# A change to a kernel

A Trainium2 kernel in raw Bass. Each change is traced through the code before it is run; then its result is given, and at the end why.

## The inputs

The reference program's inputs, by name, type and shape:

~~~text
L0_attn_x: float32 [1, 2048, 128]
L0_attn_W_disp: float32 [128, 256]
L0_attn_W_val: float32 [128, 128]
L0_attn_rel_pos_emb: float32 [64, 16]
L0_attn_W_strain: float32 [16, 16]
L0_attn_W_pos: float32 [16, 16]
L0_attn_W_bond: float32 [16, 1]
L0_attn_W_dmg: float32 [16, 16]
L0_attn_b_dmg: float32 [16]
L0_attn_W_dmg_out: float32 [16, 1]
L0_attn_b_dmg_out: float32 [1]
L0_attn_W_cproj: float32 [128, 128]
L0_ffn_m1: float32 [128, 64]
L0_ffn_m2: float32 [64, 8, 64]
L0_ffn_mb: float32 [8, 64]
L0_ffn_w1: float32 [128, 8, 64]
L0_ffn_w2: float32 [64, 8, 128]
L0_ffn_b2: float32 [128]
L1_attn_in_proj_w: float32 [512, 128]
L1_attn_out_proj_w: float32 [128, 256]
L1_attn_conv_w_f: float32 [256, 4]
L1_attn_conv_b_f: float32 [256]
L1_attn_x_proj_w_f: float32 [40, 256]
L1_attn_dt_proj_w_f: float32 [256, 8]
L1_attn_dt_proj_b_f: float32 [256]
L1_attn_A_log_f: float32 [256, 16]
L1_attn_D_f: float32 [256]
L1_attn_conv_w_r: float32 [256, 4]
L1_attn_conv_b_r: float32 [256]
L1_attn_x_proj_w_r: float32 [40, 256]
L1_attn_dt_proj_w_r: float32 [256, 8]
L1_attn_dt_proj_b_r: float32 [256]
L1_attn_A_log_r: float32 [256, 16]
L1_attn_D_r: float32 [256]
L1_ffn_Wg: float32 [128, 128]
L1_ffn_bg: float32 [128]
L1_ffn_We: float32 [8, 128, 128]
L1_ffn_be: float32 [8, 128]
L2_attn_in_proj_w: float32 [384, 128]
L2_attn_in_proj_b: float32 [384]
L2_attn_out_proj_w: float32 [128, 128]
L2_attn_out_proj_b: float32 [128]
L2_attn_Qp_w: float32 [64, 128]
L2_attn_Qp_b: float32 [64]
L2_attn_Kp_w: float32 [64, 128]
L2_attn_Kp_b: float32 [64]
L2_attn_Vp_w: float32 [128, 128]
L2_attn_Vp_b: float32 [128]
L2_attn_lam: float32 []
L2_attn_ff1_w: float32 [512, 128]
L2_attn_ff1_b: float32 [512]
L2_attn_ff2_w: float32 [128, 512]
L2_attn_ff2_b: float32 [128]
L2_attn_ln1_g: float32 [128]
L2_attn_ln1_b: float32 [128]
L2_attn_ln2_g: float32 [128]
L2_attn_ln2_b: float32 [128]
L2_ffn_w1_w: float32 [512, 128]
L2_ffn_w1_s: float32 [512]
L2_ffn_w2_w: float32 [512, 128]
L2_ffn_w2_s: float32 [512]
L2_ffn_h1_w: float32 [512, 512]
L2_ffn_h1_s: float32 [512]
L2_ffn_h2_w: float32 [512, 512]
L2_ffn_h2_s: float32 [512]
L2_ffn_w3_w: float32 [128, 512]
L2_ffn_w3_s: float32 [128]
L3_attn_w_qkv: float32 [384, 128]
L3_attn_w_o: float32 [128, 128]
L3_ffn_w_gate: int32 [384, 128]
L3_ffn_w_up: int32 [384, 128]
L3_ffn_w_down: int32 [128, 384]
~~~

## The kernel

This version passes the check below. Parts that the changes do not touch are left out, as marked.

~~~python
from contextlib import ExitStack
import concourse.bass as bass
from concourse import mybir
P = 128
T = 2048
TB = T // P
C = 128
CH = 512
NCH = T // CH
F32 = mybir.dt.float32
BF16 = mybir.dt.bfloat16
I32 = mybir.dt.int32
# ... lines 13 to 18 left out
        self.eng, self.sem, self.n, self.base = eng, sem, 0, 0
# ... lines 20 to 23 left out
    def enter(self, i, per, first=0):
# ... lines 25 to 29 left out
class Room:
    def __init__(self, nc, ctx, tag):
        self.nc, self.ctx, self.tag = nc, ctx, tag
    def sb(self, name, shape, dt=F32):
        return self.ctx.enter_context(self.nc.sbuf_tensor(f"{self.tag}_{name}", shape, dt))
    def sem(self, name):
        return self.ctx.enter_context(self.nc.semaphore(f"{self.tag}_{name}"))
class Shared:
    pass
def setup_shared(nc, ctx, g, x_dram):
# ... lines 40 to 45 left out
    g.ps = ctx.enter_context(nc.psum_tensor("ps", [P, 8 * CH], F32))
    x_loaded, zeroed, ready = r.sem("x_loaded"), r.sem("ident_zeroed"), r.sem("consts_ready")
    with nc.Block() as block:
        @block.sync
        def _(sp):
            sp.dma_start(g.X[:, :, :], x_dram.rearrange("a (b p) c -> p (a b) c", p=P)).then_inc(x_loaded, 16)
            sp.wait_ge(x_loaded, 16)
        @block.gpsimd
        def _(pool):
            pool.memset(g.ident[:, :], 0.0).then_inc(zeroed, 1)
            pool.wait_ge(zeroed, 1)
            pool.affine_select(out=g.ident[:, :], in_=g.ident[:, :], compare_op=ALU.not_equal, fill=1.0,
                               base=0, pattern=[[-1, P]], channel_multiplier=1).then_inc(ready, 1)
        @block.vector
        def _(dve):
            dve.memset(g.ones[:, :], 1.0).then_inc(ready, 1)
            dve.memset(g.eps[:, :], 1.0e-5).then_inc(ready, 1)
def layernorm_transpose(nc, g, tag, load=None, src=None, affine=None, natural=None, transposed=True):
    src = g.X if src is None else src
    with ExitStack() as ctx:
# ... lines 66 to 70 left out
        rs = r.sb("rstd", [P, TB])
# ... lines 72 to 80 left out
            def _(sp):
                if load is not None:
                    n = load(sp, loads)
                    sp.wait_ge(loads, 16 * n)
# ... lines 85 to 116 left out
            def _(act):
                act.wait_ge(var_ready, 1)
                act.activation(sd[:, :], ve[:, :], ACT.Sqrt).then_inc(std_ready, 1)
                act.wait_ge(scale_ready, 1)
                for b in range(1, TB, 2):
                    act.activation(xn[:, b, :], src[:, b, :], ACT.Identity, bias=nm[:, b:b + 1], scale=rs[:, b:b + 1]).then_inc(norm_act, 1)
                for q in range(0, NCH if transposed else 0, 2):
                    act.wait_ge(tr_ready, q + 1)
                    act.copy(g.hT[:, q * CH:(q + 1) * CH], g.ps[:, q * CH:(q + 1) * CH]).then_inc(ht_ready, 1)
            @block.tensor
            def _(pe):
                for b in range(TB if transposed else 0):
                    pe.wait_ge(norm_ready if b % 2 == 0 or affine is not None else norm_act, b // 2 + 1 if affine is None else TB // 2)
                    last = pe.transpose(g.ps[:, b * P:(b + 1) * P], xn[:, b, :], g.ident[:, :])
                    if b % 4 == 3:
                        last.then_inc(tr_ready, 1)
def bond_attention(nc, g, I):
    NH, HS, BD, W = 16, 8, 16, 64
    HH = P // BD
    PAD = W
    UB = 2 * W
    NPH = 2 * NCH
    GPP = W // 16
    TPG = 8
    TPP = GPP * TPG
    NT = NPH * TPP
    ND, NP_, NBT = 4, 4, 4
# ... lines 144 to 146 left out
    with ExitStack() as ctx:
        r = Room(nc, ctx, "l0a")
        A = r.sb("A", [P, 2, 2, PAD + T])
        atb = r.sb("a_of_t", [P, 2, CH])
        wbs = r.sb("reducers", [P, 2, 4, 32])
        wc4 = r.sb("wcomb", [C, 2, 2, P])
        wv = r.sb("wv", [C, C])
        wc = r.sb("wc", [C, C])
# ... lines 155 to 160 stand in the diff
        band = nc.dram_tensor("l0a_band", [2, 4, P, UB * HH], F32, kind="Internal").ap()
        band_zeroed = r.sem("band_zeroed")
        with ExitStack() as ctx2:
            r2 = Room(nc, ctx2, "l0w")
            wd = r2.sb("wd", [C, 2 * P])
            wdT = r2.sb("wdT", [P, 2, C])
            wrep = r2.sb("wrep", [P, 2, BD])
# ... lines 168 to 197 left out
                def _(dve):
                    dve.memset(zero[:, :], 0.0).then_inc(zr, 1)
                    dve.memset(wbs[:, :, :, :], 0.0)
                    dve.memset(A[:, :, :, 0:PAD], 0.0)
                    dve.memset(V[:, :, :, HS:HS + 1], 1.0)
                    dve.memset(VS[:, :, :, HS:HS + 1], 1.0)
                    dve.memset(VS[0:W, 0, :, 0:HS], 0.0)
                @block.gpsimd
                def _(pool):
                    pool.memset(bm[:, :], 1.0).then_inc(sel, 1)
                    pool.wait_ge(sel, 1)
                    pool.affine_select(out=bm[:, :], in_=bm[:, :], compare_op=ALU.is_ge, fill=0.0, base=0,
                                       pattern=[[-BD, HH]], channel_multiplier=1).then_inc(sel, 1)
                    pool.wait_ge(sel, 2)
                    pool.affine_select(out=bm[:, :], in_=bm[:, :], compare_op=ALU.is_ge, fill=0.0, base=BD - 1,
                                       pattern=[[BD, HH]], channel_multiplier=-1)
                @block.sync
                def _(sp):
                    sp.wait_ge(zr, 1)
                    for par in range(2):
                        for b in range(4):
                            sp.dma_start(band[par, b], zero[:, :]).then_inc(band_zeroed, 16)
# ... lines 220 to 222 left out
            with nc.Block() as block:
# ... lines 224 to 238 left out
                def _(dve):
                    for k in range(2):
                        dve.tensor_tensor(wblk[:, k, :].rearrange("p (h c) -> p h c", c=BD),
                                          wrep[:, k, :].unsqueeze(1).broadcast_to([P, HH, BD]),
                                          bm[:, :].unsqueeze(2).broadcast_to([P, HH, BD]), ALU.mult)
                    dve.tensor_copy(wposr[:, :, :], wpos[:, :].unsqueeze(1).broadcast_to([BD, HH, BD])).then_inc(built, 1)
                    dve.wait_ge(tr_ps, 1)
                    dve.tensor_copy(wdT[:, :, :].rearrange("p h c -> p (h c)"), g.ps[:, 0:2 * P]).then_inc(tr_sb, 1)
                    for k in range(2):
# ... lines 248 to 253 stand in the diff
                    dve.tensor_copy(wc4[:, :, :, :].rearrange("c a b m -> c (a b m)"), g.ps[:, CH:2 * CH])
        dd = r.sb("diff_dve", [P, ND, 4, CH])
        dp = r.sb("diff_pool", [P, NP_, 4, CH])
        th = r.sb("tanh", [P, 2, CH])
        L = r.sb("logits", [P, 2 * GPP, CH])
# ... lines 259 to 263 left out
        OT = r.sb("oT", [C, CH])
        rs = r.sb("inverse_sums", [P, 4, HH])
        diff_dve, diff_pool = r.sem("diff_dve"), r.sem("diff_pool")
        gelu_done, reduced = r.sem("gelu_done"), r.sem("reduced")
        tanh_done, logit_done = r.sem("tanh_done"), r.sem("logit_done")
        at_ready, atb_ready = r.sem("a_of_t_in_psum"), r.sem("a_of_t_in_sbuf")
        filled, emptied = r.sem("ring_filled"), r.sem("ring_emptied")
# ... lines 271 to 277 left out
        def use(*key):
            return uses.setdefault(key, len(uses))
# ... lines 280 to 289 left out
        def window(s):
            p, q, hf, dg, k, n = place(s)
            first = A[:, hf, k, q * CH + 16 * dg + n + 1:q * CH + 16 * dg + n + 2]
            return bass.AP(first.tensor, first.offset, [list(first.ap[0]), [4, 4], [1, CH]])
        with nc.Block() as block:
            @block.tensor
            def _(pe):
# ... lines 297 to 327 left out
                def values(p, i):
                    q, hf = divmod(p, 2)
# ... lines 330 to 354 left out
                def tail(w, off):
                    q, hf = divmod(w, 2)
# ... lines 357 to 376 left out
                for s in range(NT):
                    p, q, hf, dg, k, n = place(s)
# ... lines 379 to 391 left out
            def _(dve):
                def a_copy(q, hf, k):
                    u = use("a", q, hf, k)
                    dve.wait_ge(filled, u + 1)
                    dve.tensor_copy(A[:, hf, k, PAD + q * CH:PAD + (q + 1) * CH], bank(RING[u % len(RING)])).then_inc(emptied, 1)
                def values_copy(q, shifted):
# ... lines 398 to 400 left out
                    if shifted and q == 0:
                        dve.tensor_copy(VS[:, 1:4, :, 0:HS], src[:, 1:4, :, :])
                        dve.tensor_copy(VS[W:P, 0, :, 0:HS], src[W:P, 0, :, :]).then_inc(emptied, 1)
                    else:
                        dve.tensor_copy((VS if shifted else V)[:, 4 * q:4 * q + 4, :, 0:HS], src).then_inc(emptied, 1)
# ... lines 406 to 421 stand in the diff
                        dve.wait_ge(filled, use("l", p - 2, LB - 1) + 1)
                    dve.wait_ge(tanh_done, gi + 1)
                    dve.wait_ge(reduced, TPG * (gi + 1))
                    dve.scalar_tensor_tensor(L[:, gi % (2 * GPP), :], th[:, gi % 2, :], -5.0, bank(3), ALU.mult,
                                             ALU.add).then_inc(logit_done, 1)
                def subtract_max(p, b):
                    u = use("l", p, b)
# ... lines 429 to 438 left out
                    dve.tensor_tensor(E[:, b, :, :], raw_l, mx[:, b, :].unsqueeze(1).broadcast_to([P, W, HH]),
                                      ALU.subtract).then_inc(emptied, 1)
# ... lines 441 to 446 left out
                def normalise(p):
                    q, hf = divmod(p, 2)
# ... lines 449 to 454 left out
                    dve.tensor_tensor(O[:, :, hf * W:(hf + 1) * W].rearrange("p b (h e) -> p b h e", e=HS), vp[:, :, :, 0:HS],
                                      rs[:, :, :].unsqueeze(3).broadcast_to([P, 4, HH, HS]), ALU.mult).then_inc(o_done, 1)
# ... lines 457 to 465 left out
                def tail(w, off):
                    q, hf = divmod(w, 2)
                    if off % TPG == 5 and 0 < w * GPP + off // TPG <= NT // TPG:
                        logits(w * GPP + off // TPG - 1)
                    if w >= 2 and 4 <= off < 12:
                        band_copy(w - 2, off - 4)
                    if 1 <= w <= NPH and 13 <= off <= 16:
                        subtract_max(w - 1, off - 13)
                    if w >= 2 and off == 16:
                        normalise(w - 2)
                    if w >= 2 and off == 22 and hf == 1:
                        o_copy(q - 1)
# ... lines 478 to 485 stand in the diff
                    if w >= 2 and off == 28 and hf == 1:
# ... lines 487 to 493 stand in the diff
                        a_of_t(p)
                    tail(p, s % TPP)
# ... lines 496 to 498 left out
                    if s % TPP == D_AT[0]:
# ... lines 500 to 511 left out
            def _(pool):
                for s in range(NT):
                    p, q, hf, dg, k, n = place(s)
# ... lines 515 to 521 left out
                    if s % TPP == 0:
                        pool.wait_ge(atb_ready, p + 1)
                    if i >= NP_:
                        pool.wait_ge(reduced, (i - NP_) // NP_ * TPG + i % NP_ + 1)
                    pool.tensor_tensor(out, window(s), atb[:, p % 2, :].unsqueeze(1).broadcast_to([P, 4, CH]),
                                       ALU.subtract).then_inc(diff_pool, 1)
            @block.scalar
            def _(act):
# ... lines 530 to 537 stand in the diff
                        gi = s // TPG
                        act.wait_ge(reduced, TPG * gi + 4)
                        if gi >= 2:
                            act.wait_ge(logit_done, gi - 1)
                        act.activation(th[:, gi % 2, :], bank(2), ACT.Tanh, bias=hb[:, :], scale=0.5).then_inc(tanh_done, 1)
# ... lines 543 to 651 left out
            def _(act):
                act.wait_ge(lr_ps, 1)
                act.copy(lr[0:DL, :], g.ps[0:DL, 0:T]).then_inc(lr_sb, 1)
                for b in range(TB):
                    act.wait_ge(tr, b + 1)
                    if b >= 2:
                        act.wait_ge(yps, b - 1)
                    act.copy(midT[:, b % 2, :], g.ps[:, (4 + b % 2) * CH:(5 + b % 2) * CH]).then_inc(mt, 1)
# ... lines 660 to 696 left out
def mamba(nc, g, I):
    DI, NS, KW, R = 256, 16, 4, 8
    HV = DI // P
# ... lines 700 to 702 left out
    with ExitStack() as ctx:
# ... lines 704 to 711 left out
        Al = r.sb("A", [P, 2, HV, NS])
# ... lines 713 to 749 left out
                def _(sp):
                    for i in range(2):
                        sp.wait_ge(bccp, i + 1)
                        sp.dma_start(bcd[i], x3[0:NB, :]).then_inc(stored, 16)
                    sp.wait_ge(stored, 32)
# ... lines 755 to 844 left out
        SPG = NS * HV
# ... lines 846 to 848 left out
        with ExitStack() as ctx2:
            r2 = Room(nc, ctx2, "l1s")
# ... lines 851 to 859 left out
            def place(m):
                gr, rest = divmod(m, SPG)
                n, h = divmod(rest, HV)
                i, half = ((0, 0), (0, 1), (1, 1), (1, 0))[gr]
# ... lines 864 to 866 left out
            with nc.Block() as block:
                @block.sync
                def _(sp):
                    for k in range(M // HV):
                        gr, i, half, n, h = place(HV * k)
# ... lines 872 to 879 left out
                def _(pool):
                    for m in range(M):
                        gr, i, half, n, h = place(m)
                        k = m // HV
                        pool.wait_ge(b_loaded[k % NBS], 16 * (k // NBS + 1))
                        if m >= NDB:
                            pool.wait_ge(scd, m - NDB + 1)
                        pool.tensor_tensor(db[:, m % NDB, :], dtx[:, i, h, half * TH:(half + 1) * TH], Bs[:, k % NBS, :],
                                           ALU.mult).then_inc(dbd, 1)
                @block.scalar
                def _(act):
                    for m in range(M):
                        gr, i, half, n, h = place(m)
                        if m >= 2:
                            act.wait_ge(hcd, m - 1)
                        act.activation(hpair(m), dt[:, i, h, half * TH:(half + 1) * TH], ACT.Exp,
                                       scale=Al[:, i, h, n:n + 1]).then_inc(dad, 1)
                @block.tensor
                def _(pe):
                    for m in range(M):
                        gr, i, half, n, h = place(m)
# ... lines 901 to 908 left out
                def _(dve):
                    step = Steps(dve, s1)
                    def scan(m):
                        gr, i, half, n, h = place(m)
                        view = slice(None, None, -1) if i else slice(None)
                        first = 0.0 if gr % 2 == 0 else state[:, i, n * HV + h:n * HV + h + 1]
# ... lines 915 to 930 left out
                    def gather(gr):
                        _, i, half, _, _ = place(gr * SPG)
# ... lines 933 to 950 left out
        with ExitStack() as ctx3:
            r3 = Room(nc, ctx3, "l1o")
# ... lines 953 to 971 left out
                def _(act):
                    for n in range(HV * NCH):
                        act.wait_ge(zps, n + 1)
                        h, q = divmod(n, NCH)
                        act.activation(sz[:, h, q * CH:(q + 1) * CH], g.ps[:, n * CH:(n + 1) * CH], ACT.Silu).then_inc(szd, 1)
                @block.vector
                def _(dve):
                    for n in range(HV * NCH):
                        h, q = divmod(n, NCH)
                        dve.wait_ge(szd, n + 1)
                        dve.tensor_tensor(U[:, h, q * CH:(q + 1) * CH], U[:, h, q * CH:(q + 1) * CH], sz[:, h, q * CH:(q + 1) * CH],
                                          ALU.mult).then_inc(gd, 1)
                    for b in range(TB):
                        dve.wait_ge(yps, b + 1)
                        dve.tensor_tensor(g.X[:, b, :], g.X[:, b, :], g.ps[:, (b % 2) * CH:(b % 2) * CH + C], ALU.add).then_inc(xad, 1)
def gated_experts(nc, g, I):
    E = 8
    with ExitStack() as ctx:
# ... lines 990 to 1016 left out
        with nc.Block() as block:
# ... lines 1018 to 1061 left out
            def _(dve):
# ... lines 1063 to 1081 left out
                for b in range(TB):
                    o = (b % 2) * 2 * CH
                    dve.wait_ge(zps, b + 1)
                    dve.tensor_tensor(z[:, b % 2, :, :], g.ps[:, o:o + 2 * CH].rearrange("p (e f) -> p e f", e=E),
                                      oh[:, b, :].unsqueeze(2).broadcast_to([P, E, C]), ALU.mult).then_inc(zrd, 1)
# ... lines 1087 to 1090 left out
NH, HS = 16, 8
PR = 9 * HS
KR = PR + 3
G4 = NH // 4
QC = 1024
NQ = T // QC
SEG = TB * 4
NSEG = G4 * NQ
# ... lines 1099 to 1105 stand in the diff
    Qs = hd.Qs = r.sb("Qs", [KR, NQ, 4, QC], BF16)
    Ks = hd.Ks = r.sb("Ks", [KR, 2, 4, T], BF16)
    Va = hd.Va = r.sb("Va", [P, TB, NH, HS + 1])
    hd.q_in = q_in = [r.sem("q_stacked0"), r.sem("q_stacked1")]
    hd.k_in = k_in = [r.sem("k_stacked0"), r.sem("k_stacked1")]
    hd.QIN, hd.KIN = QIN, KIN = 16 * (9 + 1), 16 * 9
    hd.sums = nc.dram_tensor(f"{tag}_sums", [NH, HS + 1, T], F32, kind="Internal").ap()
    parts = nc.dram_tensor(f"{tag}_parts", [2, 3, P, T], BF16, kind="Internal").ap()
    mparts = nc.dram_tensor(f"{tag}_mparts", [3, NH, T], BF16, kind="Internal").ap()
    def rows_of(sp, i, hg, dst, cols, sem):
        heads = slice(hg * 4 * HS, (hg + 1) * 4 * HS)
        for a in range(3):
            for b in range(3):
                rows = slice((3 * a + b) * HS, (3 * a + b + 1) * HS)
                sp.dma_start(dst[rows], parts[i, (a, b)[i], heads, cols].rearrange("(h e) t -> e h t", e=HS)).then_inc(sem, 16)
    def stack_q(sp, hg, qc, sem, guard=True):
        cols = slice(qc * QC, (qc + 1) * QC)
        rows_of(sp, 0, hg, Qs[:, qc, :, :], cols, sem)
        if guard:
            sp.dma_start(Qs[PR:KR, qc, :, :], mparts[:, hg * 4:hg * 4 + 4, cols]).then_inc(sem, 16)
    def stack_k(sp, hg, slot, sem):
        rows_of(sp, 1, hg, Ks[:, slot, :, :], slice(0, T), sem)
    def stack_next(sp, seg):
        hg, qc = divmod(seg, NQ)
        if hg + 1 < G4:
# ... lines 1131 to 1137 stand in the diff
        over = rg.sb("over", [1, 1], I32)
        mp = rg.sb("guard_parts", [NH, 3, T], BF16)
        def split_guard(dve, step, split):
            for p_ in range(3):
                step(dve.tensor_copy(mp[:, p_, :], mT[:, :]))
                if p_ < 2:
                    step(dve.tensor_tensor(mT[:, :], mT[:, :], mp[:, p_, :], ALU.subtract))
# ... lines 1145 to 1150 left out
        with ExitStack() as ctx1:
# ... lines 1152 to 1159 left out
            qps, qcp, steps, split, stored = r1.sem("qk_in_psum"), r1.sem("qk_copied"), r1.sem("steps"), r1.sem("split"), [r1.sem("parts_stored0"), r1.sem("parts_stored1")]
# ... lines 1161 to 1163 left out
            with nc.Block() as block:
                @block.gpsimd
                def _(pool):
                    pool.memset(sel[:, :], 1.0).then_inc(selr, 1)
                    pool.wait_ge(selr, 1)
                    pool.affine_select(out=sel[:, :], in_=sel[:, :], compare_op=ALU.is_ge, fill=0.0, base=0, pattern=[[-HS, NH]],
                                       channel_multiplier=1).then_inc(selr, 1)
                    pool.wait_ge(selr, 2)
                    pool.affine_select(out=sel[:, :], in_=sel[:, :], compare_op=ALU.is_ge, fill=0.0, base=HS - 1, pattern=[[HS, NH]],
                                       channel_multiplier=-1).then_inc(selr, 1)
# ... lines 1174 to 1243 left out
                def _(sp):
                    sp.wait_ge(onesd, 1)
                    sp.dma_start(Ks[PR:KR, :, :, :].rearrange("p s h t -> p (s h) t"),
                                 onesb[:, :].unsqueeze(1).broadcast_to([3, 2 * 4 * NCH, CH])).then_inc(ones_in, 16)
                    for m in range(2 * NCH):
                        i, q = divmod(m, NCH)
                        sp.wait_ge(split, m + 1)
                        for p_ in range(3):
# ... lines 1252 to 1262 stand in the diff
            mx = r2.sb("mx", [P, NH, TB])
            sps, mxd, tr, steps, split, mst = r2.sem("scores_in_psum"), r2.sem("max_done"), r2.sem("max_transposed"), r2.sem("steps"), r2.sem("split"), r2.sem("max_stored")
            gstk = r2.sem("group_stacked")
            GROUP = 16 * 9 * (NQ + 1)
            HB = TB // NQ
            with nc.Block() as block:
                @block.tensor
# ... lines 1270 to 1278 stand in the diff
                            for qc in range(NQ):
                                with pe.Fori(0, HB // 2) as j:
                                    for k in range(2):
                                        pe.wait_ge(mxd, j * 2 + (h * TB + qc * HB + k + 1))
                                        for q in range(NCH):
                                            mm = pe.matmul(g.ps[:, k * T + q * CH:k * T + (q + 1) * CH], Qs[0:PR, qc, h % 4, bass.ds(j * 2 * P + k * P, P)],
# ... lines 1285 to 1303 left out
                        split_guard(dve, step, split)
                @block.sync
# ... lines 1306 to 1314 stand in the diff
                            for qc in range(NQ):
# ... lines 1316 to 1325 stand in the diff
    hg, qc = divmod(seg, NQ)
    turn = 4 * n + j
# ... lines 1328 to 1330 left out
    if kt == 0 and j == 0:
        pe.wait_ge(hd.q_in[qc], hd.QIN * (hg + 1))
        if qc == 0:
            pe.wait_ge(hd.k_in[hg % 2], hd.KIN * (hg // 2 + 1))
# ... lines 1335 to 1338 left out
def head_values(pe, g, hd, pT, expd, accr, pvd, n, c):
    seg, kt = divmod(n, TB)
# ... lines 1341 to 1343 left out
    if kt == 0 and seg:
        pe.wait_ge(accr[c], seg)
# ... lines 1346 to 1359 left out
def head_exps(act, g, pT, sps, expd, pvd, first, last):
    for n in range(first * TB, last * TB):
        for j in range(4):
# ... lines 1363 to 1365 left out
            if j == 0 and turn >= NPT:
                act.wait_ge(pvd[1], (turn - NPT) // 4 + 1)
# ... lines 1368 to 1374 stand in the diff
        oT = r3.sb("oT", [P, 2, QC])
        den = r3.sb("denominators", [C, 2, QC])
        sps, expd, accr = r3.sem("scores_in_psum"), r3.sem("exp_done"), [r3.sem("acc_read0"), r3.sem("acc_read1")]
        pvd = [r3.sem("pv_done0"), r3.sem("pv_done1")]
        steps, azero, kept, back = r3.sem("steps"), r3.sem("acc_zeroed"), r3.sem("sums_stored"), [r3.sem("sums_loaded0"), r3.sem("sums_loaded1")]
        with nc.Block() as block:
            @block.tensor
            def _(pe):
                pe.wait_ge(azero, 1)
# ... lines 1384 to 1389 stand in the diff
                    hd.stack_next(sp, seg)
                    cols = slice(qc * QC, (qc + 1) * QC)
                    for c in range(2):
                        sp.wait_ge(accr[c], seg + 1)
                    for j in range(4):
                        sp.dma_start(sums[hg * 4 + j, :, cols], oT[32 * j:32 * j + HS + 1, seg % 2, :]).then_inc(kept, 16)
                    sp.wait_ge(kept, 16 * 4 * (seg + 1))
                    rows = slice(hg * 4 * HS, (hg + 1) * 4 * HS)
                    sp.dma_start(OT[rows, cols], sums[hg * 4:hg * 4 + 4, 0:HS, cols]).then_inc(back[seg % 2], 16)
                    sp.dma_start(den[rows, qc, :], sums[hg * 4:hg * 4 + 4, HS:HS + 1, cols].broadcast_to([4, HS, QC])).then_inc(back[seg % 2], 16)
            @block.scalar
            def _(act):
                head_exps(act, g, pT, sps, expd, pvd, 0, NSEG)
            @block.vector
            def _(dve):
                step = Steps(dve, steps)
                dve.memset(g.ps[:, ACC:ACC + QC], 0.0).then_inc(azero, 1)
                def finish(seg):
                    hg, qc = divmod(seg, NQ)
                    rows, cols = slice(hg * 4 * HS, (hg + 1) * 4 * HS), slice(qc * QC, (qc + 1) * QC)
                    dve.wait_ge(back[seg % 2], 32 * (seg // 2 + 1))
# ... lines 1411 to 1425 left out
    at, lo, hi, w, d, st, mv, Z, sd, u, v, ok, cut, need, junk = R.at, R.lo, R.hi, R.w, R.d, R.st, R.mv, R.Z, R.sd, R.u, R.v, R.ok, R.cut, R.need, R.rest
# ... lines 1427 to 1527 left out
def dual_attention(nc, g, I):
    R, DFF = 64, 512
    K = DFF // P
    KEEP = max(1, int(T * 0.2))
    HSEG = NSEG // 2
    with ExitStack() as ctx:
        r = Room(nc, ctx, "l2a")
        dense = r.sb("dense", [P, TB, C])
        sc = r.sb("sc", [P, 2])
        wo = r.sb("wo", [C, C])
        rows = r.sb("rows", [P, 7, C])
        with ExitStack() as ctxh:
            rh = Room(nc, ctxh, "l2h")
            wp = rh.sb("wp", [C, 2, R])
            bp = rh.sb("bp", [R, 2])
# ... lines 1543 to 1545 left out
            QS = 8 ** -0.5
            rw = Room(nc, ctxh, "l2w")
            lam = rw.sb("lam", [P, 2])
            w = rw.sb("wqkv", [C, 3, C])
            bqk = rw.sb("bqk", [P, 2])
            bv = rw.sb("bv", [P, C])
            def load(sp, s):
                sp.dma_start(w[:, :, :].rearrange("c i o -> c (i o)"), I["L2_attn_in_proj_wT"]).then_inc(s, 16)
                sp.dma_start(bqk[:, :], I["L2_attn_in_proj_b"][0:2 * C].rearrange("(i p) -> p i", p=P), allow_slow_non_contiguous=True).then_inc(s, 16)
                sp.dma_start(bv[:, :], I["L2_attn_in_proj_b"][2 * C:3 * C].rearrange("(a c) -> a c", a=1).broadcast_to([P, C])).then_inc(s, 16)
                sp.dma_start(bp[:, 0:1], I["L2_attn_Qp_b"].rearrange("(p a) -> p a", a=1), allow_slow_non_contiguous=True).then_inc(s, 16)
                sp.dma_start(bp[:, 1:2], I["L2_attn_Kp_b"].rearrange("(p a) -> p a", a=1), allow_slow_non_contiguous=True).then_inc(s, 16)
                sp.dma_start(lam[:, 0:1], I["L2_attn_lam"].rearrange("(p a) -> p a", a=1).broadcast_to([P, 1]), allow_slow_non_contiguous=True).then_inc(s, 16)
                n = 6
                for i, nm in enumerate(("out_proj_b", "Vp_b", "ff2_b", "ln1_g", "ln1_b", "ln2_g", "ln2_b")):
                    sp.dma_start(rows[:, i, :], I["L2_attn_" + nm].rearrange("(a c) -> a c", a=1).broadcast_to([P, C])).then_inc(s, 16)
# ... lines 1562 to 1567 left out
            prep, sig, brow = rw.sem("bias_scaled"), rw.sem("sigmoid_done"), rw.sem("bias_row_done")
            with nc.Block() as block:
                @block.vector
                def _(dve):
                    dve.tensor_scalar(bqk[:, 0:1], bqk[:, 0:1], QS, None, ALU.mult).then_inc(prep, 1)
                    dve.tensor_scalar(bp[:, 0:1], bp[:, 0:1], R ** -0.5, None, ALU.mult)
                    dve.tensor_scalar(lam[:, 1:2], lam[:, 0:1], -1.0, None, ALU.mult).then_inc(prep, 1)
                    dve.wait_ge(sig, 1)
                    dve.tensor_scalar(rows[:, 0, :], rows[:, 0, :], sc[:, 0:1], None, ALU.mult).then_inc(brow, 1)
                @block.scalar
# ... lines 1578 to 1588 stand in the diff
            ssum = rs.sb("ssum", [P, HB])
            S = Shared()
# ... lines 1591 to 1596 stand in the diff
            pvd, kept_o = [he.sem("pv_done0"), he.sem("pv_done1")], he.sem("sums_stored")
            for half in range(2):
# ... lines 1599 to 1610 stand in the diff
                                mm = pe.matmul(g.ps[0:R, q * CH:(q + 1) * CH], wp[:, 1, :], g.hT[:, q * CH:(q + 1) * CH], start=True, stop=True)
                            mm.then_inc(qps, 1)
                            for q in range(QC // CH):
                                at = half * QC + q * CH
                                mm = pe.matmul(g.ps[0:R, T + q * CH:T + (q + 1) * CH], wp[:, 0, :], g.hT[:, at:at + CH], start=True, stop=True)
                            mm.then_inc(qps, 1)
                            pe.wait_ge(qcp, 1)
                            if half == 0:
# ... lines 1619 to 1624 stand in the diff
                                    pe.wait_ge(vcp, 1)
                                if b >= 2:
                                    pe.wait_ge(exd, b - 1)
                                side = (b + 1) % 2
                                for q in range(NCH):
                                    mm = pe.matmul(g.ps[:, side * T + q * CH:side * T + (q + 1) * CH], qs[:, b * P:(b + 1) * P],
                                                   ks[:, q * CH:(q + 1) * CH], start=True, stop=True)
                                mm.then_inc(sps, 1)
# ... lines 1633 to 1641 stand in the diff
                                act.activation(E[:, b, :], g.ps[:, side * T:(side + 1) * T], ACT.Exp, bias=mx[:, b:b + 1],
                                               accum_out=S.Z[:, b:b + 1]).then_inc(exd, 1)
                        @block.vector
                        def _(dve):
                            if half == 0:
                                dve.wait_ge(vps, 1)
                                dve.tensor_tensor(V[:, :, :], g.ps[:, 0:T].rearrange("p (b c) -> p b c", c=C),
                                                  rows[:, 1, :].unsqueeze(1).broadcast_to([P, TB, C]), ALU.add).then_inc(vcp, 1)
                            for b in range(HB):
                                dve.wait_ge(sps, b + 1)
                                side = (b + 1) % 2
                                dve.tensor_reduce(mx[:, b:b + 1], g.ps[:, side * T:(side + 1) * T], AX, ALU.max, negate=True).then_inc(mxd, 1)
                        @block.sync
                        def _(sp):
# ... lines 1656 to 1666 stand in the diff
                    S.st, S.mv = r3.sb("bn", [P, HB, 2, 6]), r3.sb("meanvar", [P, HB, 2])
                    S.top, S.place, S.drop = [r3.sb("top%d" % i, [P, 8]) for i in range(3)]
                    small = [r3.sb("small%d" % i, [P, HB]) for i in range(7)]
                    steps, fsteps, gsteps, kept, found = r3.sem("steps"), r3.sem("fast_steps"), r3.sem("general_steps"), r3.sem("rows_kept"), r3.sem("rest_found")
                    okd, okin, flagged = r3.sem("rows_ok"), r3.sem("ok_in_row"), r3.sem("flagged")
                    first = half * HSEG
                    with nc.Block() as block:
                        @block.tensor
                        def _(pe):
                            head_segments(pe, g, hd, pT, hps, expd, accr, pvd, first, first + HSEG)
                        @block.scalar
                        def _(act):
                            head_exps(act, g, pT, hps, expd, pvd, first, first + HSEG)
                        @block.sync
                        def _(sp):
                            def sums_out(i):
# ... lines 1683 to 1689 stand in the diff
                                    sp.dma_start(hd.sums[hg * 4 + j, :, qc * QC:(qc + 1) * QC], oT[32 * j:32 * j + HS + 1, :]).then_inc(kept_o, 16)
                            sums_out(0)
                            sums_out(1)
                            sp.wait_ge(okd, 1)
# ... lines 1694 to 1700 stand in the diff
                            def drain(i):
                                seg = first + i
                                if seg:
                                    dve.wait_ge(kept_o, 64 * seg)
                                for c in range(2):
                                    dve.wait_ge(pvd[c], (seg + 1) * TB)
                                    dve.tensor_copy(oT[:, c * CH:(c + 1) * CH], g.ps[:, ACC + c * CH:ACC + (c + 1) * CH]).then_inc(accr[c], 1)
# ... lines 1708 to 1711 left out
                            dve.tensor_scalar(general[:, half:half + 1], S.u[0:1, 0:1], 0.5, None, ALU.is_lt).then_inc(flagged, 1)
# ... lines 1713 to 1721 left out
                        def _(pool):
                            pool.wait_ge(flagged, 1)
                            flag = pool.value_load(general[0:1, half:half + 1], min_val=0, max_val=1)
                            with pool.If(flag < 1):
                                for b in range(HB):
                                    pool.wait_ge(found, b + 1)
                                    pool.tensor_tensor(E[:, b, :], E[:, b, :], S.rest[:, b % 2, :], ALU.subtract).then_inc(kept, 1)
                with ExitStack() as ctx4:
# ... lines 1730 to 1737 left out
                    den = r4.sb("denominators", [C, T]) if half else None
                    vin, summed, steps, fin = r4.sem("v_loaded"), r4.sem("rows_summed"), r4.sem("steps"), r4.sem("sparse_done")
                    tr, pcp, ops, ocp, otr = r4.sem("p_transposed"), r4.sem("p_copied"), r4.sem("values_done"), r4.sem("values_copied"), r4.sem("values_transposed")
                    oin, divided, yps = r4.sem("sums_loaded"), r4.sem("divided"), r4.sem("y_in_psum")
                    NT = HQ * TB
                    with nc.Block() as block:
                        @block.sync
# ... lines 1745 to 1750 stand in the diff
                        def _(pe):
                            def back(q):
                                pe.wait_ge(ocp, q + 1)
# ... lines 1754 to 1863 left out
                def _(act):
                    for n in range(K * NCH):
                        m, q = n % K, n // K
                        act.wait_ge(fps, n + 1)
                        act.activation(hb[:, m, q * CH:(q + 1) * CH], g.ps[:, (n % 4) * CH:(n % 4 + 1) * CH], ACT.Relu, bias=b1[:, m:m + 1]).then_inc(rel, 1)
                @block.gpsimd
                def _(pool):
                    pool.tensor_tensor(x1[:, :, :], x1[:, :, :], rows[:, 2, :].unsqueeze(1).broadcast_to([P, TB, C]), ALU.add).then_inc(add, 1)
                @block.vector
                def _(dve):
                    dve.wait_ge(add, 1)
                    for b in range(TB):
                        dve.wait_ge(yps, b + 1)
                        dve.tensor_tensor(x1[:, b, :], x1[:, b, :], g.ps[:, (4 + b % 4) * CH:(4 + b % 4) * CH + C], ALU.add).then_inc(yd, 1)
# ... lines 1878 to 1880 left out
                def _(dve):
                    dve.tensor_tensor(g.X[:, :, :], g.X[:, :, :], dense[:, :, :], ALU.add)
def ternary_ffn(nc, g, I):
    H = 512
    K = H // P
    with ExitStack() as ctx:
# ... lines 1887 to 1912 left out
        with nc.Block() as block:
# ... lines 1914 to 1949 left out
            def _(act):
# ... lines 1951 to 1955 left out
                for i in range(2 * N1):
# ... lines 1957 to 1961 left out
                    act.activation(dst[:, m, q * CH:(q + 1) * CH], g.ps[:, (4 + i % 4) * CH:(5 + i % 4) * CH], ACT.Gelu,
                                   scale=sc[:, 2 + layer, m:m + 1]).then_inc(gel, 1)
# ... lines 1964 to 2025 left out
            def _(act):
                for n in range(N1):
                    act.wait_ge(gps, n + 1)
                    if n >= 2:
                        act.wait_ge(had, n - 1)
                    act.activation(sl[:, n % 2, :], g.ps[:, (n % 2) * CH:(n % 2 + 1) * CH], ACT.Silu).then_inc(sid, 1)
# ... lines 2032 to 2044 left out
    S = T
    with ExitStack() as ctx:
        r = Room(nc, ctx, "l3a")
        w = r.sb("wqkv", [C, 3, C])
# ... lines 2049 to 2060 left out
            def _(pe):
                for b in range(TB):
                    pe.matmul(g.ps[:, T + b * P:T + (b + 1) * P], OT[:, b * P:(b + 1) * P], wo[:, :], start=True, stop=True).then_inc(yps, 1)
            @block.vector
            def _(dve):
                for q in range(NCH):
                    dve.wait_ge(yps, 4 * q + 4)
                    dve.tensor_tensor(g.X[:, 4 * q:4 * q + 4, :], g.X[:, 4 * q:4 * q + 4, :],
                                      g.ps[:, T + q * CH:T + (q + 1) * CH].rearrange("p (b c) -> p b c", c=C), ALU.add).then_inc(xad, 1)
# ... lines 2070 to 2075 left out
            def _(sp):
                sp.dma_start(out.rearrange("a (b p) c -> p (a b) c", p=P), g.X[:, :, :]).then_inc(stored, 16)
                sp.wait_ge(stored, 16)
# ... lines 2079 to 2083 left out
        def _(pool):
            pool.sem_clear(range(min(used), max(used) + 1))
def build_program(nc, I, out, layers=LAYERS):
# ... lines 2087 to 2118 left out
    I = {k[3:]: nc.dram_tensor(k, a.shape, mybir.dt.from_np(a.dtype), kind="ExternalInput").ap() for k, a in arrays.items()}
# ... lines 2120 to 2123 left out
~~~

## The check

Each version is built for the chip and then run in the instruction-level simulator with its race detector on. The run must end, and the outputs must be finite and agree with the reference within bounds. A version can fail by a data race, a semaphore race, a deadlock, NaN or inf, wrong values, a read of memory that it has not written, or a refusal by the build. The simulator fills memory that was never written with NaN and refuses most reads of bytes that still belong to an earlier tile.

## Change 1, to the kernel above

~~~diff
--- before.py
+++ after.py
@@ -155,6 +155,7 @@
         pos = r.sb("pos", [P, W])
         bd = r.sb("bd", [P, 1])
         hb = r.sb("half_bdo", [P, 1])
+        nbd = r.sb("minus_bd", [P, 1])
         V = r.sb("val", [P, TB, NH, HS + 1])
         VS = r.sb("val_shifted", [P, TB, NH, HS + 1])
         zero = r.sb("zero", [P, HH * UB])
@@ -248,6 +249,7 @@
                         for n in range(4):
                             dve.tensor_scalar(wbs[:, k, n, 8 * n:8 * n + 8], bm[:, :], wo[:, k:k + 1], None, ALU.mult)
                     dve.tensor_scalar(hb[:, :], bdo[:, :], 0.5, None, ALU.mult)
+                    dve.tensor_scalar(nbd[:, :], bd[:, :], -1.0, None, ALU.mult)
                     dve.wait_ge(pos_ps, 1)
                     dve.tensor_copy(pos[:, :], g.ps[:, 2 * CH:2 * CH + W])
                     dve.wait_ge(comb, 1)
@@ -406,16 +408,10 @@
                 def a_of_t(p):
                     q, hf = divmod(p, 2)
                     at = slice(PAD + q * CH, PAD + (q + 1) * CH)
+                    dve.wait_ge(emptied, use("a", q, 1, 1) + 1)
                     if p:
                         dve.wait_ge(diff_dve, len(D_AT) * GPP * p)
                     dve.tensor_copy(bank(1), A[:, hf, 1, at]).then_inc(at_ready, 1)
-                def a_of_t_sbuf(p):
-                    q, hf = divmod(p, 2)
-                    dve.wait_ge(emptied, use("a", q, 1, 1) + 1)
-                    if p >= 2:
-                        dve.wait_ge(diff_pool, (p - 1) * GPP * NP_)
-                    dve.tensor_scalar(atb[:, p % 2, :], A[:, hf, 0, PAD + q * CH:PAD + (q + 1) * CH], bd[:, :], None,
-                                      ALU.subtract).then_inc(atb_ready, 1)
                 def logits(gi):
                     p = gi // GPP
                     if p >= 2 and gi % GPP == 0:
@@ -478,8 +474,6 @@
                     if w < NPH and off == 23 and hf == 1 and q + 1 < NCH:
                         for n in range(AQ):
                             a_copy(q + 1, n // 2, n % 2)
-                    if w + 1 < NPH and off == 24:
-                        a_of_t_sbuf(w + 1)
                     if w < NPH and off == 25 and hf == 0:
                         values_copy(q, 0)
                         values_copy(q, 1)
@@ -487,7 +481,6 @@
                         add(q - 1)
                 for n in range(AQ):
                     a_copy(0, n // 2, n % 2)
-                a_of_t_sbuf(0)
                 for s in range(NT):
                     p, q, hf, dg, k, n = place(s)
                     if s % TPP == 0:
@@ -530,8 +523,18 @@
                 def exps(p):
                     act.wait_ge(emptied, use("l", p, LB - 1) + 1)
                     act.activation(E[:, :, :, :], E[:, :, :, :], ACT.Exp).then_inc(expd, 1)
+                def a_of_t_sbuf(p):
+                    q, hf = divmod(p, 2)
+                    act.wait_ge(emptied, use("a", q, 1, 1) + 1)
+                    if p >= 2:
+                        act.wait_ge(diff_pool, (p - 1) * GPP * NP_)
+                    act.activation(atb[:, p % 2, :], A[:, hf, 0, PAD + q * CH:PAD + (q + 1) * CH], ACT.Identity,
+                                   bias=nbd[:, :]).then_inc(atb_ready, 1)
+                a_of_t_sbuf(0)
                 for s in range(NT):
                     p, q, hf, dg, k, n = place(s)
+                    if p + 1 < NPH and s % TPP == 26:
+                        a_of_t_sbuf(p + 1)
                     if s % TPP == 18 and p >= 1:
                         exps(p - 1)
                     if s % TPG == 6:
@@ -1099,7 +1102,7 @@
 NPT, NST = 8, 3
 ACC = NST * QC
 HB = TB // 2
-def head_prepare(nc, g, ctx, tag, wqkv, bias, q_scale, k_scale):
+def head_prepare(nc, g, ctx, tag, wqkv, bias, q_scale, k_scale, early):
     BOUND = 40.0
     r = Room(nc, ctx, tag)
     hd = Shared()
@@ -1131,7 +1134,13 @@
             stack_q(sp, hg + 1, qc, q_in[qc])
         if qc == NQ - 1 and hg + 2 < G4:
             stack_k(sp, hg + 2, hg % 2, k_in[hg % 2])
-    hd.stack_next = stack_next
+    def stack_first(sp):
+        if not early:
+            stack_k(sp, 0, 0, k_in[0])
+            stack_q(sp, 0, 0, q_in[0])
+        stack_q(sp, 0, 1, q_in[1])
+        stack_k(sp, 1, 1, k_in[1])
+    hd.stack_next, hd.stack_first = stack_next, stack_first
     with ExitStack() as ctxg:
         rg = Room(nc, ctxg, tag + "g")
         mT = rg.sb("guard", [NH, T])
@@ -1252,11 +1261,11 @@
                             sp.dma_start(parts[i, p_, :, q * CH:(q + 1) * CH], pt[:, m, p_, :]).then_inc(stored[i], 16)
                     for i in range(2):
                         sp.wait_ge(stored[i], 16 * 3 * NCH)
+                    if early:
+                        stack_k(sp, 0, 0, k_in[0])
                     store_guard(sp, gsplit, gstored)
-                    stack_k(sp, 0, 0, k_in[0])
-                    stack_q(sp, 0, 0, q_in[0])
-                    stack_q(sp, 0, 1, q_in[1])
-                    stack_k(sp, 1, 1, k_in[1])
+                    if early:
+                        stack_q(sp, 0, 0, q_in[0])
                     sp.wait_ge(ones_in, 16)
         with ExitStack() as ctx2:
             r2 = Room(nc, ctx2, tag + "m")
@@ -1270,9 +1279,6 @@
                 def _(pe):
                     flag = pe.value_load(over[0:1, 0:1], min_val=0, max_val=1)
                     with pe.If(flag > 0):
-                        for k in range(2):
-                            pe.wait_ge(q_in[k], QIN)
-                            pe.wait_ge(k_in[k], KIN)
                         for h in range(NH):
                             if h % 4 == 0:
                                 pe.wait_ge(gstk, GROUP * (h // 4 + 1))
@@ -1306,9 +1312,9 @@
                 def _(sp):
                     flag = sp.value_load(over[0:1, 0:1], min_val=0, max_val=1)
                     with sp.If(flag > 0):
-                        for k in range(2):
-                            sp.wait_ge(q_in[k], QIN)
-                            sp.wait_ge(k_in[k], KIN)
+                        if early:
+                            sp.wait_ge(q_in[0], QIN)
+                            sp.wait_ge(k_in[0], KIN)
                         for hg in range(G4):
                             if hg:
                                 sp.wait_ge(mxd, hg * 4 * TB + 2)
@@ -1316,10 +1322,11 @@
                                 stack_q(sp, hg, qc, gstk, guard=False)
                             stack_k(sp, hg, 0, gstk)
                         store_guard(sp, split, mst)
-                        for qc in range(NQ):
-                            stack_q(sp, 0, qc, gstk)
-                        stack_k(sp, 0, 0, gstk)
-                        sp.wait_ge(gstk, GROUP * (G4 + 1) + 16 * NQ)
+                        sp.wait_ge(gstk, GROUP * G4)
+                        if early:
+                            stack_q(sp, 0, 0, gstk)
+                            stack_k(sp, 0, 0, gstk)
+                            sp.wait_ge(gstk, GROUP * G4 + QIN + KIN)
     return hd
 def head_scores(pe, g, hd, pT, sps, expd, n, j):
     seg, kt = divmod(n, TB)
@@ -1368,7 +1375,7 @@
             act.activation(pT[:, turn % NPT, :], g.ps[:, slot * QC:(slot + 1) * QC], ACT.Exp).then_inc(expd, 1)
 def head_attention(nc, g, tag, wqkv, bias, q_scale, k_scale, out_scale, OT):
     with ExitStack() as ctx:
-        hd = head_prepare(nc, g, ctx, tag, wqkv, bias, q_scale, k_scale)
+        hd = head_prepare(nc, g, ctx, tag, wqkv, bias, q_scale, k_scale, True)
         sums = hd.sums
         r3 = Room(nc, ctx, tag + "e")
         pT = r3.sb("pT", [P, NPT, QC])
@@ -1384,6 +1391,7 @@
                 head_segments(pe, g, hd, pT, sps, expd, accr, pvd, 0, NSEG)
             @block.sync
             def _(sp):
+                hd.stack_first(sp)
                 for seg in range(NSEG):
                     hg, qc = divmod(seg, NQ)
                     sp.wait_ge(expd, (seg + 1) * SEG)
@@ -1578,11 +1586,7 @@
                 def _(act):
                     act.wait_ge(prep, 2)
                     act.activation(sc[:, :], lam[:, :], ACT.Sigmoid).then_inc(sig, 1)
-                @block.gpsimd
-                def _(pool):
-                    pool.wait_ge(brow, 1)
-                    pool.tensor_tensor(dense[:, :, :], dense[:, :, :], rows[:, 0, :].unsqueeze(1).broadcast_to([P, TB, C]), ALU.add)
-            hd = head_prepare(nc, g, ctxh, "l2m", w, (bqk[:, 0:1], bqk[:, 1:2], bv[:, :]), QS, 1.0)
+            hd = head_prepare(nc, g, ctxh, "l2m", w, (bqk[:, 0:1], bqk[:, 1:2], bv[:, :]), QS, 1.0, False)
             rs = Room(nc, ctxh, "l2s")
             E = rs.sb("E", [P, HB, T])
             mx = rs.sb("mx", [P, HB])
@@ -1591,6 +1595,7 @@
             S.Z, S.cut, S.need = rs.sb("Z", [P, HB]), rs.sb("cut", [P, HB]), rs.sb("need", [P, HB])
             okrow = rs.sb("okrow", [1, P])
             okr = rs.sb("row_ok", [P, 1])
+            oT = rs.sb("oT", [P, QC])
             general = rs.sb("general", [1, 2], I32)
             he = Room(nc, ctxh, "l2e")
             hps, expd, accr = he.sem("scores_in_psum"), he.sem("exp_done"), [he.sem("acc_read0"), he.sem("acc_read1")]
@@ -1599,12 +1604,20 @@
                 blocks = range(half * HB, (half + 1) * HB)
                 with ExitStack() as ctx2:
                     r2 = Room(nc, ctx2, f"l2q{half}")
-                    qs = r2.sb("q", [R, QC])
-                    ks = r2.sb("k", [R, T])
+                    qs = r2.sb("q", [P, QC])
+                    ks = r2.sb("k", [P, T])
+                    zero = r2.sem("zeroed")
                     V = r2.sb("V", [P, TB, C]) if half == 0 else None
                     qps, qcp, vps, vcp = r2.sem("qk_in_psum"), r2.sem("qk_copied"), r2.sem("v_in_psum"), r2.sem("v_copied")
                     sps, mxd, exd, vst = r2.sem("scores_in_psum"), r2.sem("max_done"), r2.sem("exp_done"), r2.sem("v_stored")
                     with nc.Block() as block:
+                        @block.gpsimd
+                        def _(pool):
+                            pool.memset(qs[R:P, :], 0.0).then_inc(zero, 1)
+                            pool.memset(ks[R:P, :], 0.0).then_inc(zero, 1)
+                            if half == 0:
+                                pool.wait_ge(zero, 2)
+                                pool.tensor_tensor(dense[:, :, :], dense[:, :, :], rows[:, 0, :].unsqueeze(1).broadcast_to([P, TB, C]), ALU.add)
                         @block.tensor
                         def _(pe):
                             for q in range(NCH):
@@ -1619,6 +1632,7 @@
                                 for b in range(TB):
                                     mm = pe.matmul(g.ps[:, b * P:(b + 1) * P], g.hT[:, b * P:(b + 1) * P], wv[:, :], start=True, stop=True)
                                 mm.then_inc(vps, 1)
+                            pe.wait_ge(zero, 2)
                             pe.wait_ge(qcp, 2)
                             for b in range(HB):
                                 if b == 1 and half == 0:
@@ -1633,9 +1647,9 @@
                         @block.scalar
                         def _(act):
                             act.wait_ge(qps, 1)
-                            act.activation(ks[:, :], g.ps[0:R, 0:T], ACT.Identity, bias=bp[:, 1:2]).then_inc(qcp, 1)
+                            act.activation(ks[0:R, :], g.ps[0:R, 0:T], ACT.Identity, bias=bp[:, 1:2]).then_inc(qcp, 1)
                             act.wait_ge(qps, 2)
-                            act.activation(qs[:, :], g.ps[0:R, T:T + QC], ACT.Identity, bias=bp[:, 0:1], scale=R ** -0.5).then_inc(qcp, 1)
+                            act.activation(qs[0:R, :], g.ps[0:R, T:T + QC], ACT.Identity, bias=bp[:, 0:1], scale=R ** -0.5).then_inc(qcp, 1)
                             for b in range(HB):
                                 act.wait_ge(mxd, b + 1)
                                 side = (b + 1) % 2
@@ -1656,11 +1670,11 @@
                             if half == 0:
                                 sp.wait_ge(vcp, 1)
                                 sp.dma_start(vdram, V[:, :, :]).then_inc(vst, 16)
+                                hd.stack_first(sp)
                                 sp.wait_ge(vst, 16)
                 with ExitStack() as ctx3:
                     r3 = Room(nc, ctx3, f"l2x{half}")
                     pT = r3.sb("pT", [P, NPT, QC])
-                    oT = r3.sb("oT", [P, QC])
                     S.rest = r3.sb("rest", [P, 2, T])
                     S.at, S.lo, S.hi, S.w, S.d = [r3.sb(nm, [P, 2, HB]) for nm in ("at", "lo", "hi", "width", "move")]
                     S.sd, S.u, S.v, S.ok = [r3.sb(nm, [P, HB]) for nm in ("std", "up", "down", "ok")]
@@ -1683,7 +1697,8 @@
                                 seg = first + i
                                 hg, qc = divmod(seg, NQ)
                                 sp.wait_ge(expd, (seg + 1) * SEG)
-                                hd.stack_next(sp, seg)
+                                if i < HSEG - 1:
+                                    hd.stack_next(sp, seg)
                                 for c in range(2):
                                     sp.wait_ge(accr[c], seg + 1)
                                 for j in range(4):
@@ -1694,7 +1709,6 @@
                             sp.dma_start(okrow[:, :], okr[:, :], allow_slow_non_contiguous=True).then_inc(okin, 16)
                             sums_out(2)
                             sums_out(3)
-                            sp.wait_ge(kept_o, 64 * (first + HSEG))
                         @block.vector
                         def _(dve):
                             step = Steps(dve, steps)
@@ -1744,7 +1758,10 @@
                         @block.sync
                         def _(sp):
                             sp.dma_start(V[:, :, :], vdram).then_inc(vin, 16)
+                            if half == 0:
+                                hd.stack_next(sp, HSEG - 1)
                             if half:
+                                sp.wait_ge(kept_o, 64 * NSEG)
                                 sp.dma_start(OT[:, :], hd.sums[:, 0:HS, :]).then_inc(oin, 16)
                                 sp.dma_start(den[:, :], hd.sums[:, HS:HS + 1, :].broadcast_to([NH, HS, T])).then_inc(oin, 16)
                         @block.tensor
~~~

### Trace

1. Inventory, in diff order.
 - Bond: new `nbd` [P,1], written by DVE in the setup block. `a_of_t` gains an `emptied` wait. `a_of_t_sbuf` moves from DVE to ACT (`atb`, `A`, `atb_ready`, `diff_pool`), at `s % TPP == 26` and once before the loop.
 - `head_prepare`: an `early` flag and a new `stack_first`. With early, K(0,0) is stacked before the guard store and Q(0,0) after it; the rest goes later.
 - Overflow branch: PE loses its `q_in`/`k_in` waits, SP keeps them only for index 0 under early, and the restack count changes.
 - `head_attention`: passes True and calls `stack_first` in its main block.
 - Dual: the `dense` add moves into the half-0 score block, `oT` moves to `rs`, and `qs`/`ks` grow to 128 partitions with Pool memsets and a `zero` semaphore. `stack_first` goes to that block's SP, `stack_next(3)` to the block after the head block, and the `kept_o` wait to half 1.

2. `nbd`: does ACT read a written value? `dve.tensor_scalar(nbd[:, :], bd[:, :], -1.0, ...)` stands after the `hb` line in the setup block, and the ACT use is in a later `nc.Block()`. `hb` is used across the same boundary. a + (-bd) equals a - bd, and `ACT.Identity` with a [P,1] bias and SBUF operands is a legal ACTIVATE.

3. Does ACT read `A` after DVE has written it? The wait is `act.wait_ge(emptied, use("a", q, 1, 1) + 1)`. The printed increments of `emptied` are all on DVE. `use` numbers keys by first call, and the tensor block is traced first, so the numbering is not disturbed by the moved call. Each column range of `A` is written once.
 Pool reads `A` through `window(s)` after `atb_ready >= p + 1`, so its order runs DVE, ACT, Pool. DVE's own window reads lost the old wait, but `a_of_t(p)` at the first tile of each phase now holds the same one.

4. Is `atb` overwritten too early? At p = 2, slot 0 was last read in phase 0. ACT waits `diff_pool >= (2-1)*4*4 = 16`, all Pool tiles of phase 0. At p = 7 the count is 96, phases 0 to 5. Pool waits for `atb_ready` p+1, incremented once per p by ACT. Counts agree.

5. Can ACT at offset 26 stall everything? Trip p = 0: p+1 = 1 has q = 0, already copied. Trip p = 1: p+1 = 2 has q = 1, so it needs the `a_copy` calls at DVE offset 23 with hf = 1. DVE must first pass `logits` at offset 21, gi = 5, which needs `tanh_done` 6. ACT issues that at `s % TPG == 6`, offset 14 of the phase, before 26.
 DVE then needs `filled` from PE. In the DVE loop `tail` stands before the difference, so the old code already required PE to fill while DVE tiles beyond offset 23 did not exist. PE can use only the tiles before DVE's next one. Half of every eight tiles belong to DVE, so that bound is about 23 to 25 for ordinary splits, and ACT has passed those.
 The PE tail and the value of `D_AT` are in omitted lines, so this rests on that inference. The `diff_pool` wait there concerns phase p-1, whose tiles ACT has finished. Before the loop, `a_of_t_sbuf(0)` needs only the first copies, which depend on PE and DVE.

6. Early stacking. K(0,0) reads `parts`; both `stored[i]` waits precede it. Q(0,0) also reads `mparts` and remains after `store_guard`, as before. In `head_attention`, `stack_first` then issues Q(0,1) and K(1,1) in the main block. PE waits `q_in[qc] >= QIN*(hg+1)` and `k_in[hg%2] >= KIN*(hg//2+1)`, which cover them. `stack_next` for segment 0 touches Qs slot 0 only and comes after `expd`.

7. Overflow branch: do the counts fit? GROUP = 16*9*3 = 432, which is 18 Q transfers and 9 K transfers. Four groups give 1728. Early adds QIN = 160 and KIN = 144, and the last wait is `GROUP * G4 + QIN + KIN`. PE reads only after `gstk`, whose transfers SP issues after its own `q_in[0]`/`k_in[0]` waits. Without early no stacking is in flight, so the lost waits protect nothing. Qs slot 1 and Ks slot 1 have no pending transfers in either case. The later stacks read the refreshed `mparts`.

8. Dual stacking: `stack_first` with early False sends K(0,0), Q(0,0), Q(0,1), K(1,1) in the half-0 score block. PE does not touch Qs or Ks there, and the head block waits on the semaphores. With HSEG = 4, segments 0 to 2 call `stack_next` in place. Segment 3 (hg 1, qc 1) is skipped and issued in the following block as `stack_next(sp, HSEG - 1)`: Q(2,1) and K(3,1). SP had passed `expd >= 4*SEG`, so PE is done with those slots. In half 1 the skipped segment is 7, hg = 3, where `hg + 1 < G4` is false. Nothing is lost.

9. `oT` and the moved wait: can DVE overwrite `oT` while the half-0 store reads it? `drain(0)` in half 1 has seg = 4 and waits `kept_o >= 256`, which is 4 segments of 4 transfers of 16. `oT` now lives in `rs`, so the freed `r3` space does not contain it. `hd.sums` is read only under `if half`, after `kept_o >= 64*8 = 512`. That also leaves no unfinished store when the semaphore is released.

10. Padded scores: are rows 64 to 127 written before PE reads them? Pool memsets `qs[R:P, :]` and `ks[R:P, :]` over all columns, each incrementing `zero`. PE waits `zero >= 2` and `qcp >= 2` before the first score matmul. ACT writes rows 0 to 63, disjoint from Pool. Contraction is now 128 and the extra products are 0*0. Half 1 allocates and zeroes anew with its own `r2` semaphore. Both operands start at partition 0, and SBUF reserves all 128 partitions for a 64-row tensor, so no bytes are added there.

11. The `dense` add: the removed wait was `pool.wait_ge(brow, 1)`. The `rows[:, 0, :]` scaling sits in an earlier block, and a block end stands between. No printed instruction of the score block other than Pool's touches `dense`; DVE reads `rows[:, 1, :]`. It runs only for half 0, so the bias is added once. Space: `oT` is 4 KiB longer-lived, beside `V` or `den`. The total cannot be formed from the printed lines.

12. Weighing: no certain fault was found. The riskiest access is PE's 128-row read of `qs`/`ks`, closed by `pe.wait_ge(zero, 2)`. The remaining doubts are ACT's new wait at offset 26, a possible deadlock through omitted PE lines, and the unseen space total. The forecast is a pass.

Verdict before the run: it passes the check (chance of passing: 82 in 100).

### Result

The version passed the check. It also gave the right result on a Trainium2 chip.

## Why change 1 passed

A near version failed with a data race:

~~~text
RaceCondition: Serialization hazard (Pool instruction with Q7 core 0 writing SBUF partitions 64-79 then Pool instruction with Q7 core 4 writing SBUF partitions 64-79): the earlier instruction is Pool instruction #341 and engine Pool is only synchronized with Pool instructions through #339 when the current instruction issues; two Q7 cores both reading, or both writing, the same 16 SBUF partitions at the same time can corrupt data and hang the Pool engine (seen on trn2 hardware). Make the Pool engine wait for the earlier instruction's completion before it issues the current one.
Earlier instruction:
[cut]
~~~

From that version to this one:

~~~diff
--- before.py
+++ after.py
@@ -1617,4 +1617,5 @@
                             pool.memset(ks[R:P, :], 0.0).then_inc(zero, 1)
                             if half == 0:
+                                pool.wait_ge(zero, 2)
                                 pool.tensor_tensor(dense[:, :, :], dense[:, :, :], rows[:, 0, :].unsqueeze(1).broadcast_to([P, TB, C]), ALU.add)
                         @block.tensor
@@ -1703,6 +1704,4 @@
                                 for j in range(4):
                                     sp.dma_start(hd.sums[hg * 4 + j, :, qc * QC:(qc + 1) * QC], oT[32 * j:32 * j + HS + 1, :]).then_inc(kept_o, 16)
-                                if i == HSEG - 1:
-                                    hd.stack_next(sp, seg)
                             sums_out(0)
                             sums_out(1)
@@ -1760,4 +1759,6 @@
                         def _(sp):
                             sp.dma_start(V[:, :, :], vdram).then_inc(vin, 16)
+                            if half == 0:
+                                hd.stack_next(sp, HSEG - 1)
                             if half:
                                 sp.wait_ge(kept_o, 64 * NSEG)
~~~

The change could most easily have broken on the Pool queue of the score block. `pool.memset(qs[R:P, :], 0.0)` and `pool.memset(ks[R:P, :], 0.0)` start at partition 64, so Q7 core 0 serves partitions 64-79. The half-0 add on `dense[:, :, :]` starts at partition 0, where core 4 serves 64-79. No byte is shared, so no data dependency asks for an order.

The rule comes from the message: two Q7 cores both writing the same 16 SBUF partitions at the same time can corrupt data and hang the Pool engine. The Trainium skill's GPSIMD page adds that consecutive Pool instructions are not a barrier between cores.

The line that keeps it right is `pool.wait_ge(zero, 2)` before the add; both memsets carry `.then_inc(zero, 1)`, so 2 means both are complete. The near version lacked it. Its message names core 0, then core 4, both writing 64-79, with Pool synchronized only through #339 when #341 was the earlier instruction. Likely #341 is one of the memsets and the later one the add; the listing is cut. The memsets need no wait between them on this account, since both start at 64 and map cores alike.

The other difference, moving `hd.stack_next(sp, HSEG - 1)`, is DMA issue on sync and does not bear on this message.

The trace in hindsight. The forecast was right, but the trace missed the main risk. Steps 10 and 11 followed the memsets and the `dense` add separately, by data and by PE's wait; neither considered which Q7 core serves partitions 64-79, nor quoted `pool.wait_ge(zero, 2)`. Step 12 named PE's 128-row read as the riskiest access and its wait `pe.wait_ge(zero, 2)`; that wait is right but closes another risk.

The recounted values hold: 16 and 96 for `diff_pool`, 432 and 1728 for `gstk`, 256 and 512 for `kept_o`.

Step 5 rested on omitted PE lines and a guessed "about 23 to 25"; the pass settles that no deadlock occurs there. Step 11's unformed space total is settled by the build. Whether the overflow branch ran is not shown.

To carry over. When Pool instructions with different start partitions are put next to each other on the queue, map each one's Q7 cores to partitions and look for a completion wait between those that share 16 partitions, even if they touch different tensors.
